# A change to a kernel

A Trainium2 kernel in raw Bass. Each change is traced through the code before it is run; then its result is given, and at the end why.

## The inputs

The reference program's inputs, by name, type and shape:

~~~text
L0_attn_x: float32 [8, 256, 128]
L0_attn_Wq: float32 [128, 128]
L0_attn_bq: float32 [128]
L0_attn_Wk: float32 [128, 128]
L0_attn_bk: float32 [128]
L0_attn_Wv: float32 [128, 128]
L0_attn_bv: float32 [128]
L0_attn_Wo: float32 [128, 128]
L0_attn_bo: float32 [128]
L0_ffn_router_w: float32 [8, 128]
L0_ffn_router_bias: float32 [8]
L0_ffn_sw1: float32 [128, 256]
L0_ffn_sw3: float32 [128, 256]
L0_ffn_sw2: float32 [256, 128]
L0_ffn_ew1: float32 [8, 128, 128]
L0_ffn_ew2: float32 [8, 128, 128]
~~~

## The kernel

This version passes the check below. Parts that the changes do not touch are left out, as marked.

~~~python
from contextlib import ExitStack
import numpy as np
import concourse.bass as bass
from concourse import mybir
F32 = mybir.dt.float32
F32R = mybir.dt.float32r
ALU = mybir.AluOpType
ACT = mybir.ActivationFunctionType
AX = mybir.AxisListType
P = 128
NB, S = 8, 256
H, HD = 16, 8
TOK = NB * S
NTILE = TOK // P
GT = 512
NG = TOK // GT
TPG = GT // P
QT = S // P
NT = 4
HPS = 4
NHALF = NB * NT * QT
NMAX = 3
NE = 8
PIECES = 16
NSH = 2
NSHARED = NG * NSH
SHARED = range(NE, NE + NSHARED)
NUNITS = NG * (NSH + NE)
NHB = 4
VW = HD + 1
ROWS = 32
COPIES = ((1, 0, 0), (0, 0, 1))
NC = 4
WARM = 10
SHIFT_D = (0, 4)
NDIRECT = 2 * NT
SCALE = float(np.float32(1.0) / np.sqrt(np.float32(HD)))
EPS = 1e-5
SPLIT = 512 + NE * P
W1, W3, E1, W2, E2, RW = 0, 256, 512, 512 + NE * P, 512 + NE * P + 256, 512 + 2 * NE * P + 256
WCOLS = RW + NE
class Slot:
    def __init__(self, s=None, m=None):
        self.s, self.m, self.pv, self.jobs = s, m, [], []
def lay_out_slots():
    slots = [Slot() for _ in range(14)]
    for n in range(12):
        slots[n + 2].m = n
    for n, job in ((0, ("first", 0)), (0, ("first", 1)), (0, ("high", 0)), (1, ("first", 2)),
                   (2, ("first", 3)), (2, ("first", 4)), (3, ("first", 5)), (4, ("first", 6)), (5, ("first", 7)), (7, ("k", 1)),
                   (8, ("v", 1)), (8, ("store", (1, 1))), (9, ("q", 1)), (9, ("store", (1, 0))), (10, ("shift", 0)),
                   (10, ("v", 0)), (11, ("k", 2)), (12, ("q", 2)), (12, ("split rw", 0))):
        slots[n].jobs.append(job)
    at, m = {}, 12
    for s in range(NHALF):
        slot = at[s] = Slot(s, m if m < NHALF else None)
        m += 1
        if s >= 2:
            slot.pv.append(s - 2)
        slots.append(slot)
    for s in range(NHALF, NHALF + NUNITS + 12):
        at[s] = Slot()
        slots.append(at[s])
    for p in (NHALF - 2, NHALF - 1):
        at[p + 2].pv.append(p)
    def put(s, *jobs):
        at[s].jobs += jobs
    put(0, ("store", (2, 1)), ("store", (2, 0)), ("load w", 0))
    put(1, ("bo", 0))
    for n in range(NG):
        put(2 + 2 * n, ("add bo", n))
    for n, job in ((2, ("v", 2)), (7, ("k", 3)), (8, ("store", (3, 1))), (15, ("q", 3)), (16, ("store", (3, 0))), (16, ("v", 3))):
        put(n, job)
    for n in range(PIECES):
        put(18 + 2 * n, ("split w", n))
    for b in range(1, NB):
        slot = next(n for n in range(len(slots)) if slots[n].m == 8 * b + 7) + 1
        slots[slot].jobs.insert(0, ("shift", b))
    route = (("route0", 1), ("sig", 2), ("route1", 3), ("route2", 4), ("route3", 6), ("rank", 8), ("route4", 9), ("den", 10),
             ("route5", 11))
    for b in range(NB - 1):
        first = 8 * (b + 1)
        for kind, n in (("norm", 2), ("attT", 3), ("wo", 5), ("y", 6), ("yT", 9)):
            put(first + n, (kind, b))
        if b < NB - 2:
            put(first + 14, ("router0", b))
            put(first + 15, ("router", b))
        if b % 2:
            for kind, n in route:
                put(first + 15 + n, (kind, b // 2))
            if b // 2 < 2:
                put(first + 32, ("combT", b // 2))
                put(first + 34, ("load gates", b // 2))
    for u in range(NUNITS):
        put(NHALF + u, ("unit", u))
        put(NHALF + u + 2, ("down", u))
    for n, job in ((2, ("norm", NB - 1)), (4, ("attT", NB - 1)), (5, ("wo", NB - 1)), (5, ("y", NB - 1)), (8, ("router0", NB - 2)),
                   (8, ("router", NB - 2)), (10, ("yT", NB - 1)), (12, ("router0", NB - 1)), (12, ("router", NB - 1)),
                   (13, ("combT", 2)), (15, ("load gates", 2)), (24, ("combT", 3)), (26, ("load gates", 3))):
        put(NHALF + n, job)
    for kind, n in route:
# ... lines 102 to 109 left out
    for slot in slots:
        slot.jobs += [("rstd2", n) for kind, n in slot.jobs if kind == "finT"]
    return slots
def group_of(u):
    if u in SHARED:
        return divmod(u - SHARED.start, NSH)
    e = u if u < NE else u - NSHARED
    return e // NE, NSH + e % NE
def first_of(g):
    return min(u for u in range(NUNITS) if group_of(u)[0] == g)
def last_of(g):
    return max(u for u in range(NUNITS) if group_of(u)[0] == g)
FIN = [(g, 0, TPG) for g in range(NG - 1)] + [(NG - 1, t, t + TPG // 2) for t in (0, TPG // 2)]
def build_layer(nc, x, x_t, w_attn, w_first, b_first, b_rows, w_ffn, out):
    ctx = ExitStack()
    with ctx:
        def sb(name, shape, dt=F32):
            return ctx.enter_context(nc.sbuf_tensor(name, shape, dt))
        def sem(name):
            return ctx.enter_context(nc.semaphore(name))
        gate_dram = nc.dram_tensor("gate_scratch", (NG, NE, GT), F32, kind="Internal").ap()
# ... lines 131 to 137 left out
        wf_hi = sb("wf_hi", [P, SPLIT], F32R)
        wf_lo = sb("wf_lo", [P, SPLIT], F32R)
        rw_parts = sb("rw_parts", [P, 2, NE], F32R)
        ident = sb("ident", [P, P])
        earlier = sb("earlier", [P, NE, NE])
        minus_half = sb("minus_half", [P, TPG])
        first_cols = sb("first_cols", [P, 4 * NT + 2])
        b1, b1_low, low_rows = first_cols[:, 0:2 * NT], first_cols[:, 2 * NT:4 * NT], first_cols[:, 4 * NT:]
        xs = sb("xs", [P, NTILE, P])
        yt_hi = sb("yt_hi", [P, TOK], F32R)
        yt_lo = sb("yt_lo", [P, TOK], F32R)
        xt = sb("xt", [P, TOK])
        qstack = sb("qstack", [P, NT, TOK], F32R)
        kstack = sb("kstack", [P, NT, TOK], F32R)
        stacks = (qstack, kstack)
        gates_mem = sb("gates_mem", [P, 2, NE * GT])
        qk = gates_mem[:, 0, 0:2 * GT].rearrange("p (i t) -> p i t", i=2)
        parts = [gates_mem[:, 1, n * 4 * GT:(n + 1) * 4 * GT].rearrange("p (i h t) -> p i h t", i=2, h=2).bitcast(F32R)
                 for n in range(2)]
        v = sb("v", [P, NTILE * H // 2, 3 * VW])
        v_parts = v[:, :, :].rearrange("p n (k w) -> p n k w", k=3)
        top = sb("top", [P, HPS, NT, QT])
        top_parts = sb("top_parts", [P, 2, HPS, 2, NT, QT], F32R)
        top_rows = sb("top_rows", [2 * NT * HPS, 2, S], F32R)
        probs_mem = sb("probs_mem", [P, 2 * HPS * QT * S])
        probs = probs_mem[:, :].rearrange("p (n j q) -> p n j q", n=2, j=HPS)
        w1 = probs_mem[:, 0:2 * NT * P].rearrange("p (t i d) -> p t i d", t=NT, i=2)
        first_high, first_raw = (probs_mem[:, 2 * NT * P + n * 4 * S:2 * NT * P + (n + 1) * 4 * S].rearrange(
            "p (n i t) -> p n i t", n=2, i=2) for n in range(2))
        att_raw = sb("att_raw", [P, 2, 2, S])
# ... lines 168 to 176 left out
        sel = sb("sel", [P, TPG, NE])
        diff = sb("diff", [P, TPG, NE, NE])
        tie = sb("tie", [P, TPG, NE, NE])
        rank = sb("rank", [P, TPG, NE])
        mask = sb("mask", [P, TPG, NE])
        picked = sb("picked", [P, TPG, NE])
        den = sb("den", [P, TPG])
        den_ok = sb("den_ok", [P, TPG])
        den_inv = sb("den_inv", [P, TPG])
        equal_share = sb("equal_share", [P, TPG])
        comb = sb("comb", [P, TPG, NE])
        comb_t = sb("comb_t", [NE, GT])
        hid = sb("hid", [P, NHB, GT])
        acc_t = xt[:, 0:GT]
        res2 = xt[:, GT:2 * GT].rearrange("p (t d) -> p t d", t=TPG)
        act_out = xt[:, 2 * GT:].rearrange("p (n t) -> p n t", n=2)
        stats2 = sb("stats2", [P, TPG, 6])
        mv2 = sb("mv2", [P, TPG, 2])
        rstd2 = sb("rstd2", [P, TPG])
        ring = [ctx.enter_context(nc.psum_tensor(f"ring{i}", [P, 512], F32)) for i in range(2)]
        max_bank = [ctx.enter_context(nc.psum_tensor(f"max_bank{i}", [P, 512], F32)) for i in range(NMAX)]
        pv_bank = ctx.enter_context(nc.psum_tensor("pv_bank", [P, 512], F32))
        misc_bank = ctx.enter_context(nc.psum_tensor("misc_bank", [P, 512], F32))
        sum_bank = ctx.enter_context(nc.psum_tensor("sum_bank", [P, 512], F32))
        first_bank = [ring[0], ring[1], pv_bank, sum_bank]
        acc_bank = [sum_bank] + max_bank
        xt_loaded = [sem(f"xt_loaded{n}") for n in range(NG + 1)]
        stack_set = sem("stack_set")
        x_loaded, wa_loaded, brow_loaded, rw_loaded, wf_loaded = (
            sem("x_loaded"), sem("wa_loaded"), sem("brow_loaded"), sem("rw_loaded"), sem("wf_loaded"))
        w1_loaded = [sem(f"w1_loaded{n}") for n in range(3)]
        first_cols_loaded = sem("first_cols_loaded")
        ident_set, earlier_set, v_ones_set = sem("ident_set"), sem("earlier_set"), sem("v_ones_set")
        first_proj, first_read, first_dve, first_pool = sem("first_proj"), sem("first_read"), sem("first_dve"), sem("first_pool")
        qk_hi_made, qk_lo_made = sem("qk_hi_made"), sem("qk_lo_made")
        stack_stored = [[sem(f"stack_stored{u}_{i}") for i in range(2)] for u in range(NG)]
        shift_loaded = [sem(f"shift_loaded{i}") for i in range(2)]
        max_scores, max_taken, top_split = sem("max_scores"), sem("max_taken"), sem("top_split")
        scores_made, probs_made, pv_made, pv_taken = sem("scores_made"), sem("probs_made"), sem("pv_made"), sem("pv_taken")
        misc_made, misc_act, misc_dve = sem("misc_made"), sem("misc_act"), sem("misc_dve")
        dve_chain, pool_chain = sem("dve_chain"), sem("pool_chain")
        xb_made, stats_made, y_made, yt_hi_made = sem("xb_made"), sem("stats_made"), sem("y_made"), sem("yt_hi_made")
        route_dve, route_pool = sem("route_dve"), sem("route_pool")
        gate_stored = sem("gate_stored")
        gates_loaded = [sem(f"gates_loaded{i}") for i in range(2)]
        rw_split, w_hi_made, w_split = sem("rw_split"), sem("w_hi_made"), sem("w_split")
        up_made, act_made, sh_read, hid_dve, down_made = (
            sem("up_made"), sem("act_made"), sem("sh_read"), sem("hid_dve"), sem("down_made"))
        acc_taken, fin_stats, fin_rstd, fin_out = sem("acc_taken"), sem("fin_stats"), sem("fin_rstd"), sem("fin_out")
        out_stored = sem("out_stored")
        slots = lay_out_slots()
        tail = next(n for n, slot in enumerate(slots) if ("unit", 0) in slot.jobs)
        first_s = next(n for n, slot in enumerate(slots) if slot.s == 0)
        TAKER = {"k": "act", "q": "act", "v": "act", "bo": "dve", "shift": "act", "norm": "dve", "attT": "act", "wo": "dve",
                 "yT": "dve", "router": "act", "combT": "act", "third": "hid", "finT": "dve"}
        def taker(u):
            return TAKER[u[0]]
        uses, bank_of, before = [], {}, {}
        latest, rotation = {}, 0
        early_bank = {("v", 1): (ring[1], 6), ("v", 0): (pv_bank, 7)}
        for n, slot in enumerate(slots):
            banks = ([misc_bank, sum_bank] if n < first_s else [misc_bank] if n < tail else [misc_bank, max_bank[2]] if n < tail + 3
                     else [misc_bank, pv_bank, max_bank[2]] if n < tail + 14 else [misc_bank, pv_bank])
            for kind, u in slot.jobs:
                use = ("third", u) if kind == "unit" and u in SHARED else (kind, u)
                if use[0] not in TAKER:
                    continue
                uses.append(use)
                if use in early_bank:
                    bank_of[use] = early_bank[use][0]
                    continue
                bank = banks[rotation % len(banks)]
                rotation += 1
                before[use], bank_of[use], latest[bank.name] = latest.get(bank.name), bank, use
# ... lines 251 to 254 left out
        for slot in slots:
# ... lines 256 to 262 left out
        def s_heads(s):
            return (0, 1) if s % 2 == 0 else (2, 3)
        def m_heads(m):
            return (2, 3) if m % 2 == 0 else (0, 1)
        def misc_of(u):
            return bank_of[u]
        def wait_hid(eng, u):
            eng.wait_ge(hid_dve, u + 1)
        def wait_taken(eng, u):
            if taker(u) == "hid":
                wait_hid(eng, u[1])
            else:
                eng.wait_ge({"act": misc_act, "dve": misc_dve}[taker(u)], taken[u])
        def wait_bank(eng, u):
            if u in early_bank:
                eng.wait_ge(first_read, early_bank[u][1])
            elif before[u] is not None:
                wait_taken(eng, before[u])
            elif bank_of[u] in max_bank:
                eng.wait_ge(max_taken, 2 * NHALF)
            elif bank_of[u] is pv_bank:
                eng.wait_ge(pv_taken, 2 * NB)
            elif bank_of[u] is sum_bank:
                eng.wait_ge(first_read, NDIRECT)
        def wait_stored(eng, u):
            for i in range(2):
                eng.wait_ge(stack_stored[u][i], 16 * len(COPIES[i]) * NT)
        def wait_first(eng, n):
            eng.wait_ge(*((first_dve, 1) if n == 0 else (first_pool, n)))
        def copy_rows(eng, u, i):
            k = staged.index(("qk"[i], u))
            eng.wait_ge(stack_set, 2)
            for c in sorted(range(len(COPIES[i])), key=lambda c: COPIES[i][c]):
                part = COPIES[i][c]
                eng.wait_ge(qk_lo_made if part else qk_hi_made, k + 1)
                for t in range(NT):
                    eng.dma_start(stacks[i][c:P:NC, t, tokens(u)].bitcast(F32),
                                  parts[u % 2][ROWS * t:ROWS * (t + 1), i, part, :].bitcast(F32)).then_inc(
                                      stack_stored[u][i], 16)
        def link(eng, chain, count, ins):
            count[0] += 1
            ins.then_inc(chain, 1)
            eng.wait_ge(chain, count[0])
        def tokens(g):
            return slice(g * GT, (g + 1) * GT)
        def tiles(g):
            return slice(g * TPG, (g + 1) * TPG)
        block = ctx.enter_context(nc.Block())
        @block.sync
        def _(sp):
# ... lines 313 to 315 left out
            for n, cols in enumerate(x_cols):
                if n == 2:
                    sp.wait_ge(first_proj, 3)
                sp.dma_start(xt[:, cols], x_t[:, cols]).then_inc(xt_loaded[n], 16)
                if n == 0:
                    sp.dma_start(first_cols[:, :], b_first).then_inc(first_cols_loaded, 16)
# ... lines 322 to 325 left out
            for slot in slots:
                for kind, n in slot.jobs:
                    if kind == "load w":
                        sp.dma_start(wf[:, :], w_ffn[:, 0:RW]).then_inc(wf_loaded, 16)
                    if kind == "load gates":
                        if n == 0:
                            sp.wait_ge(qk_lo_made, len(staged))
                        if n < 2:
                            for u in range(1, NG):
# ... lines 335 to 338 left out
                        src = gate_dram.rearrange("(o g) e t -> o g (e t)", o=1)[:, n, :]
                        sp.dma_start(gates_mem[:, n % 2, :], src.to_broadcast([P, NE * GT])).then_inc(gates_loaded[n % 2], 16)
                    if kind == "store" and n != (1, 0):
                        copy_rows(sp, *n)
# ... lines 343 to 345 left out
                    if kind == "norm2":
# ... lines 347 to 349 left out
                        sp.dma_start(outg[:, t, :], xs[:, t, :]).then_inc(out_stored, 16)
            sp.wait_ge(out_stored, 16 * len(FIN))
        @block.gpsimd
        def _(pool):
            cnt = [0]
            def chain(ins):
                link(pool, pool_chain, cnt, ins)
            chain(pool.memset(ident[:, :], 0.0))
            pool.affine_select(out=ident[:, :], in_=ident[:, :], compare_op=ALU.not_equal, fill=1.0, base=0,
                               pattern=[[-1, P]], channel_multiplier=1).then_inc(ident_set, 1)
            pool.memset(qstack[:, :, GT:].bitcast(F32), 0.0).then_inc(stack_set, 1)
            pool.memset(v_parts[:, :, 0:3:2, HD:VW], 1.0).then_inc(v_ones_set, 1)
            pool.memset(v_parts[:, :, 1, :], 0.0).then_inc(v_ones_set, 1)
# ... lines 363 to 368 left out
            for slot in slots:
                for kind, n in slot.jobs:
                    if kind == "split rw":
                        pool.wait_ge(rw_loaded, 16)
                        chain(pool.tensor_scalar(rw_parts[:, 0, :], rw[:, :], 1.0, None, ALU.mult))
                        pool.tensor_tensor(rw_parts[:, 1, :], rw[:, :], rw_parts[:, 0, :].bitcast(F32),
                                           ALU.subtract).then_inc(rw_split, 1)
                    if kind == "split w":
                        if n == 0:
                            pool.wait_ge(wf_loaded, 16)
                        c = cuts[n]
                        pool.tensor_scalar(wf_hi[:, c], wf[:, c], 1.0, None, ALU.mult).then_inc(w_hi_made, 1)
                        pool.wait_ge(w_hi_made, n + 1)
                        pool.tensor_tensor(wf_lo[:, c], wf[:, c], wf_hi[:, c].bitcast(F32), ALU.subtract).then_inc(w_split, 1)
                    if kind == "first" and n:
                        batch, t = divmod(n, NT)
# ... lines 385 to 391 left out
                    if kind in ("q", "k"):
# ... lines 393 to 397 left out
                        pool.tensor_tensor(part[:, i, 1, :], qk[:, i, :], part[:, i, 0, :].bitcast(F32),
                                           ALU.subtract).then_inc(qk_lo_made, 1)
                    if kind == "add bo":
                        if n == 0:
                            wait_taken(pool, ("bo", 0))
                            pool.wait_ge(x_loaded, 16 * NG)
                        pool.tensor_tensor(xs[:, tiles(n), :], xs[:, tiles(n), :],
                                           bo_all[:, None, :].to_broadcast([P, TPG, P]), ALU.add).then_inc(xb_made, 1)
                    if kind == "y":
                        pool.wait_ge(stats_made, n + 1)
                        chain(pool.tensor_scalar(rstd1[:, :], mv1[:, :, 1], EPS, None, ALU.add))
                        chain(pool.tensor_tensor(rstd1[:, :], rstd1[:, :], minus_half[:, 0:QT], ALU.pow))
                        for t in range(QT):
                            ins = pool.tensor_scalar(xs[:, QT * n + t, :], res1[:, t, :], mv1[:, t, 0:1],
                                                     rstd1[:, t:t + 1], ALU.subtract, ALU.mult)
                        ins.then_inc(y_made, 1)
                    if kind == "rstd2":
                        pool.wait_ge(fin_stats, n + 1)
                        t = slice(*FIN[n][1:])
                        chain(pool.tensor_scalar(rstd2[:, t], mv2[:, t, 1], EPS, None, ALU.add))
                        pool.tensor_tensor(rstd2[:, t], rstd2[:, t], minus_half[:, t], ALU.pow).then_inc(fin_rstd, 1)
                    if kind == "route0":
                        wait_taken(pool, ("router", 2 * n + 1))
                        pool.tensor_scalar(expl[:, :, :], expl[:, :, :], 1.0, None, ALU.add).then_inc(route_pool, 1)
                    if kind == "route1":
                        pool.wait_ge(route_dve, 3 * n + 1)
                        chain(pool.tensor_tensor(sel[:, :, :], sig[:, :, :],
                                                 brow[:, None, P:].to_broadcast([P, TPG, NE]), ALU.add))
                        for t in range(TPG):
                            ins = pool.tensor_tensor(diff[:, t, :, :], sel[:, t, None, :].to_broadcast([P, NE, NE]),
                                                     sel[:, t, :, None].to_broadcast([P, NE, NE]), ALU.subtract)
                        chain(ins)
                    if kind == "route2":
                        if n == 0:
# ... lines 432 to 434 left out
                    if kind == "route3":
# ... lines 436 to 438 left out
                        pool.tensor_tensor(diff[:, :, :, :], diff[:, :, :, :], tie[:, :, :, :],
                                           ALU.add).then_inc(route_pool, 1)
                    if kind == "route4":
                        pool.wait_ge(route_dve, 3 * n + 2)
                        chain(pool.tensor_scalar(mask[:, :, :], rank[:, :, :], 1.5, None, ALU.is_lt))
                        pool.tensor_tensor(picked[:, :, :], mask[:, :, :], sig[:, :, :], ALU.mult).then_inc(route_pool, 1)
                    if kind == "route5":
                        pool.wait_ge(route_dve, 3 * n + 3)
# ... lines 447 to 453 left out
                        if n:
                            pool.wait_ge(misc_made, made["combT", n - 1])
                        pool.tensor_tensor(comb[:, :, :], picked[:, :, :], mask[:, :, :], ALU.add).then_inc(route_pool, 1)
        @block.scalar
        def _(act):
# ... lines 459 to 466 left out
            for slot in slots:
                s = slot.s
                if s is not None:
# ... lines 470 to 472 left out
                    if i >= 2:
                        act.wait_ge(pv_made, 2 * (i - 1))
                    for r in range(2):
                        act.wait_ge(scores_made, 2 * s + r + 1)
                        nc.scalar.activation(probs[:, i % 2, s_heads(s)[r], :], ring_of["scores", 2 * s + r][:, :],
                                             ACT.Exp, scale=SCALE).then_inc(probs_made, 1)
                for p in slot.pv:
                    if p % 4 == 3:
                        act.wait_ge(pv_made, p + 1)
                        n = p // 4
                        if n >= 4:
                            act.wait_ge(misc_made, made["norm", n // 2 - 2])
                        nc.scalar.copy(att_raw[:, n // 2 % 2, n % 2, :], pv_bank[:, 0:S]).then_inc(pv_taken, 1)
                for kind, b in slot.jobs:
                    if TAKER.get(kind) == "act" or kind == "yT":
                        act.wait_ge(misc_made, made[kind, b])
                    if kind in TAKER:
                        misc = misc_of((kind, b))
                    if kind == "first":
                        batch, t = divmod(b, NT)
                        bank = first_bank[b % 4]
                        act.wait_ge(first_proj, b + 1)
                        if b == 0:
                            act.wait_ge(first_cols_loaded, 16)
                        if b >= 2:
                            wait_first(act, b - 2)
                        for i in range(2):
                            c = slice(i * NT + t, i * NT + t + 1)
                            if b:
                                nc.scalar.activation(first_raw[:, b % 2, i, :], bank[:, i * S:(i + 1) * S], ACT.Identity,
# ... lines 503 to 506 left out
                    if kind in ("q", "k"):
# ... lines 508 to 514 left out
                        if b >= 2:
                            act.wait_ge(qk_lo_made, staged.index((kind, b - 1)) + 1)
                        nc.scalar.activation(qk[:, i, :], misc[:, :], ACT.Identity, bias=bqkv[:, i:i + 1]).then_inc(misc_act, 1)
                    if kind == "v":
                        nc.scalar.copy(v_parts[:, b * TPG * H // 2:(b + 1) * TPG * H // 2, 0:3:2, 0:HD],
                                       misc[:, :].rearrange("p (n k d) -> p n k d", k=2, d=HD)).then_inc(misc_act, 1)
                    if kind == "shift":
                        if b >= 2:
                            act.wait_ge(shift_loaded[b % 2], 16 * (b // 2))
                        nc.scalar.copy(top_rows[:, b % 2, :], misc[0:2 * NT * HPS, 0:S]).then_inc(misc_act, 1)
                        wait_taken(act, (kind, b))
                        r = [NC * d + NC - 1 for d in SHIFT_D]
                        act.dma_start(qstack[r[0]:P:r[1] - r[0], :, b * S:(b + 1) * S].bitcast(F32),
                                      top_rows[:, b % 2, :].bitcast(F32)).then_inc(shift_loaded[b % 2], 16)
                    if kind == "attT":
                        nc.scalar.copy(att_t[:, :], misc[:, 0:S]).then_inc(misc_act, 1)
                    if kind == "yT":
                        nc.scalar.copy(yt_hi[:, b * S:(b + 1) * S], misc[:, 0:S]).then_inc(yt_hi_made, 1)
                    if kind == "router":
                        if b % 2 == 0 and b:
                            act.wait_ge(route_dve, 3 * (b // 2) - 2)
                        nc.scalar.activation(expl[:, QT * (b % 2):QT * (b % 2) + QT, :],
                                             misc[:, 0:QT * NE].rearrange("p (t e) -> p t e", e=NE), ACT.Exp,
                                             scale=-1.0).then_inc(misc_act, 1)
                    if kind == "combT":
                        if b:
                            act.wait_ge(gate_stored, 16 * b)
                        nc.scalar.copy(comb_t[:, :], misc[0:NE, :]).then_inc(misc_act, 1)
                    if kind == "unit":
                        act.wait_ge(up_made, b + 1)
# ... lines 545 to 551 left out
                    if kind == "accT":
                        g, t0, t1 = FIN[b]
                        if t0 == 0:
                            act.wait_ge(down_made, last_of(g) + 1)
                            if g:
                                act.wait_ge(misc_made, made["finT", g - 1])
                        c = slice(t0 * P, t1 * P)
                        nc.scalar.copy(acc_t[:, c], acc_bank[g][:, c]).then_inc(acc_taken, 1)
        @block.vector
        def _(dve):
            cnt = [0]
            def chain(ins):
                link(dve, dve_chain, cnt, ins)
            dve.memset(kstack[:, :, GT:].bitcast(F32), 1.0).then_inc(stack_set, 1)
            for slot in slots:
                if slot.m is not None:
# ... lines 568 to 576 left out
                    if m % 8 == 7:
# ... lines 578 to 583 left out
                        dve.scalar_tensor_tensor(out=lo, in0=tops, scalar=-1.0, in1=hi.bitcast(F32), op0=ALU.mult,
                                                 op1=ALU.subtract).then_inc(top_split, 1)
                for kind, b in slot.jobs:
                    if kind in TAKER:
# ... lines 588 to 595 left out
                    if kind == "bo":
                        dve.wait_ge(brow_loaded, 16)
                        dve.wait_ge(misc_made, made[kind, b])
                        dve.tensor_tensor(bo_all[:, :], misc[:, 0:P], brow[:, 0:P], ALU.add).then_inc(misc_dve, 1)
                    if kind == "norm":
                        dve.wait_ge(misc_made, made[kind, b])
# ... lines 602 to 604 left out
                        dve.tensor_tensor(att[:, :, :].rearrange("p t (n k d) -> p (t n) k d", k=2, d=HD), heads[:, :, :, 0:HD],
                                          rsum[:, :, :, None].to_broadcast([P, QT * H // 2, 2, HD]),
                                          ALU.mult).then_inc(misc_dve, 1)
                    if kind == "wo":
                        dve.wait_ge(misc_made, made[kind, b])
                        dve.wait_ge(xb_made, b // 2 + 1)
                        if b:
                            dve.wait_ge(y_made, b)
                        dve.tensor_tensor(res1[:, :, :], misc[:, 0:S].rearrange("p (t d) -> p t d", t=QT),
                                          xs[:, QT * b:QT * b + QT, :], ALU.add).then_inc(misc_dve, 1)
                        wait_taken(dve, (kind, b))
                        for t in range(QT):
                            ins = dve.bn_stats(stats1[:, t, :], res1[:, t, :])
                        chain(ins)
                        for t in range(QT):
                            ins = dve.bn_aggr(mv1[:, t, :], stats1[:, t, :])
                        ins.then_inc(stats_made, 1)
                    if kind == "yT":
                        dve.wait_ge(yt_hi_made, b + 1)
                        dve.tensor_tensor(yt_lo[:, b * S:(b + 1) * S], misc[:, 0:S],
                                          yt_hi[:, b * S:(b + 1) * S].bitcast(F32), ALU.subtract).then_inc(misc_dve, 1)
                    if kind == "sig":
                        dve.wait_ge(route_pool, 4 * b + 1)
                        dve.reciprocal(sig[:, :, :], expl[:, :, :]).then_inc(route_dve, 1)
                    if kind == "rank":
                        dve.wait_ge(route_pool, 4 * b + 2)
                        dve.tensor_reduce(rank[:, :, :], diff[:, :, :, :], AX.X, ALU.add).then_inc(route_dve, 1)
                    if kind == "den":
                        dve.wait_ge(route_pool, 4 * b + 3)
                        chain(dve.tensor_reduce(den[:, :], picked[:, :, :], AX.X, ALU.add))
                        chain(dve.tensor_scalar(den_inv[:, :], den[:, :], 1e-9, None, ALU.add))
                        dve.reciprocal(den_inv[:, :], den_inv[:, :]).then_inc(route_dve, 1)
                    if kind == "unit":
                        g, n = group_of(b)
                        dve.wait_ge(act_made, b + 1)
                        if b >= NHB:
                            dve.wait_ge(down_made, b - NHB + 1)
                        if n < NSH:
                            dve.scalar_tensor_tensor(out=act_out[:, b % 2, :], in0=act_out[:, b % 2, :], scalar=1.0,
                                                     in1=ring_of[kind, b][:, :], op0=ALU.add, op1=ALU.mult).then_inc(sh_read, 1)
                            dve.wait_ge(sh_read, b - SHARED.start + 1)
                            dve.scalar_tensor_tensor(out=hid[:, b % NHB, :], in0=act_out[:, b % 2, :], scalar=0.5,
                                                     in1=misc_of(("third", b))[:, :], op0=ALU.mult, op1=ALU.mult).then_inc(hid_dve, 1)
                        else:
                            dve.wait_ge(gates_loaded[g % 2], 16 * (g // 2 + 1))
                            e = n - NSH
                            dve.tensor_tensor(hid[:, b % NHB, :], act_out[:, b % 2, :], gates_mem[:, g % 2, e * GT:(e + 1) * GT],
                                              ALU.mult).then_inc(hid_dve, 1)
                    if kind == "finT":
                        g, t0, t1 = FIN[b]
                        dve.wait_ge(misc_made, made[kind, b])
                        if g and t0 == 0:
                            dve.wait_ge(fin_out, g)
                        dve.tensor_tensor(res2[:, t0:t1, :], misc[:, t0 * P:t1 * P].rearrange("p (t d) -> p t d", d=P),
                                          xs[:, g * TPG + t0:g * TPG + t1, :], ALU.add).then_inc(misc_dve, 1)
                        wait_taken(dve, (kind, b))
                        for t in range(t0, t1):
# ... lines 662 to 674 left out
        def _(pe):
            mm = nc.tensor.matmul
            def three(out_ap, w_hi, w_lo, m_hi, m_lo, first, last):
                mm(out_ap, w_lo, m_hi, start=first, stop=False)
                mm(out_ap, w_hi, m_lo, start=False, stop=False)
                return mm(out_ap, w_hi, m_hi, start=False, stop=last)
            def wait_ring(use):
                if ring_before[use] is None:
                    if ring_of[use] is sum_bank:
                        wait_taken(pe, latest[sum_bank.name])
                    return
                kind, n = ring_before[use]
                if kind == "scores":
                    pe.wait_ge(probs_made, n + 1)
                elif n in SHARED:
                    pe.wait_ge(sh_read, n - SHARED.start + 1)
                else:
                    pe.wait_ge(act_made, n + 1)
            def scores(s, r, kt):
                (b, t), j = divmod(s // 2, NT), s_heads(s)[r]
                rows, k = slice(ROWS * j, ROWS * (j + 1)), b * S + kt * P
                ins = mm(ring_of["scores", 2 * s + r][:, kt * S:(kt + 1) * S], kstack[rows, t, k:k + P],
                         qstack[rows, t, b * S:(b + 1) * S], start=True, stop=True)
                if kt == QT - 1:
                    ins.then_inc(scores_made, 1)
            def maxima(m, r, qt):
                (b, t), j = divmod(m // 2, NT), m_heads(m)[r]
                rows, q = slice(ROWS * j, ROWS * (j + 1)), b * S + qt * P
                ins = mm(max_bank[(2 * m + r) % NMAX][:, qt * S:(qt + 1) * S], qstack[rows, t, q:q + P],
                         kstack[rows, t, b * S:(b + 1) * S], start=True, stop=True)
                if qt == QT - 1:
                    ins.then_inc(max_scores, 1)
            def times_v(p):
# ... lines 708 to 716 left out
                for j in range(HPS):
                    ins = mm(pv_bank[32 * j:32 * j + 2 * VW, 0:S],
                             v[:, (QT * b + kt) * H // 2 + HPS * n + j, k * VW:(k + 2) * VW],
                             probs[:, p // 2 % 2, j, kt * S:(kt + 1) * S], start=p % 4 == 0, stop=p % 4 == 3)
                ins.then_inc(pv_made, 1)
            pe.wait_ge(ident_set, 1)
            for _ in range(WARM):
                mm(pv_bank[:, 0:P], ident[:, :], ident[:, :], start=True, stop=True)
            for slot in slots:
# ... lines 726 to 750 left out
                for kind, b in slot.jobs:
# ... lines 752 to 755 left out
                    if kind == "router0":
                        wait_bank(pe, ("router", b))
                    if kind == "first":
                        batch, t = divmod(b, NT)
                        if t == 0:
                            pe.wait_ge(xt_loaded[batch], 16)
                        if b < 3:
                            pe.wait_ge(w1_loaded[b], 16)
                        if b >= 4:
                            wait_first(pe, b - 4)
                        for i in range(2):
                            ins = mm(first_bank[b % 4][:, i * S:(i + 1) * S], w1[:, t, i, :], xt[:, batch * S:(batch + 1) * S],
                                     start=True, stop=True)
                        ins.then_inc(first_proj, 1)
                    if kind in ("q", "k"):
                        if (kind, b) == staged[0]:
                            pe.wait_ge(wa_loaded, 16)
                        if kind == "k":
                            pe.wait_ge(xt_loaded[b + 1], 16)
                        mm(misc[:, :], wa[:, "qk".index(kind), :], xt[:, tokens(b)], start=True, stop=True).then_inc(misc_made, 1)
                    if kind == "v":
                        for t in range(TPG):
                            ins = mm(misc[:, t * P:(t + 1) * P], xt[:, (b * TPG + t) * P:(b * TPG + t + 1) * P], wa[:, 2, :],
                                     start=True, stop=True)
                        ins.then_inc(misc_made, 1)
                    if kind == "bo":
                        mm(misc[:, 0:P], bqkv[:, 2:3].to_broadcast([P, P]), wa[:, 3, :], start=True, stop=True).then_inc(misc_made, 1)
                    if kind == "shift":
                        pe.wait_ge(top_split, b + 1)
                        for t in range(QT):
                            ins = nc.tensor.transpose(
                                misc[0:2 * NT * HPS, t * P:(t + 1) * P],
                                top_parts[:, b % 2, :, :, :, t].rearrange("p j n t -> p (j n t)").bitcast(F32), ident[:, :])
                        ins.then_inc(misc_made, 1)
# ... lines 790 to 801 left out
                    if kind == "wo":
                        wait_taken(pe, ("attT", b))
                        for t in range(QT):
                            ins = mm(misc[:, t * P:(t + 1) * P], att_t[:, t * P:(t + 1) * P], wa[:, 3, :],
                                     start=True, stop=True)
                        ins.then_inc(misc_made, 1)
                    if kind == "yT":
                        pe.wait_ge(y_made, b + 1)
                        for t in range(QT):
                            ins = nc.tensor.transpose(misc[:, t * P:(t + 1) * P], xs[:, QT * b + t, :], ident[:, :])
                        ins.then_inc(misc_made, 1)
                    if kind in ("router0", "router"):
                        misc, t = misc_of(("router", b)), int(kind == "router")
                        if kind == "router0":
                            pe.wait_ge(rw_split, 1)
                            wait_taken(pe, ("yT", b))
                        tok = slice((QT * b + t) * P, (QT * b + t + 1) * P)
                        ins = three(misc[:, t * NE:(t + 1) * NE], yt_hi[:, tok], yt_lo[:, tok],
                                    rw_parts[:, 0, :], rw_parts[:, 1, :], True, True)
                        if t:
                            ins.then_inc(misc_made, 1)
                    if kind == "combT":
                        pe.wait_ge(route_pool, 4 * b + 4)
                        for t in range(TPG):
                            ins = nc.tensor.transpose(misc[0:NE, t * P:(t + 1) * P], comb[:, t, :], ident[:, :])
                        ins.then_inc(misc_made, 1)
                    if kind == "unit":
                        g, n = group_of(b)
                        if b == 0:
                            pe.wait_ge(w_split, PIECES)
                        wait_taken(pe, ("yT", 2 * g + 1))
                        wait_ring((kind, b))
                        bank = ring_of[kind, b]
                        if n < NSH:
                            c = slice(W1 + n * P, W1 + (n + 1) * P)
                            three(bank[:, :], wf_hi[:, c], wf_lo[:, c], yt_hi[:, tokens(g)], yt_lo[:, tokens(g)], True, True)
                            wait_bank(pe, ("third", b))
                            c = slice(W3 + n * P, W3 + (n + 1) * P)
                            three(misc_of(("third", b))[:, :], wf_hi[:, c], wf_lo[:, c], yt_hi[:, tokens(g)],
                                  yt_lo[:, tokens(g)], True, True).then_inc(up_made, 1)
                        else:
                            c = slice(E1 + (n - NSH) * P, E1 + (n - NSH + 1) * P)
                            three(bank[:, :], wf_hi[:, c], wf_lo[:, c], yt_hi[:, tokens(g)], yt_lo[:, tokens(g)],
                                  True, True).then_inc(up_made, 1)
                    if kind == "down":
                        g, n = group_of(b)
                        if b == first_of(g):
                            if acc_bank[g] is sum_bank:
                                pe.wait_ge(probs_made, 2 * NHALF)
                            elif acc_bank[g].name in latest:
                                wait_taken(pe, latest[acc_bank[g].name])
                            if g:
                                pe.wait_ge(max_taken, 2 * NHALF)
                        wait_hid(pe, b)
                        c = W2 + n * P
# ... lines 857 to 864 left out
_ARGS = ("x", "x_t", "w_attn", "w_first", "b_first", "b_rows", "w_ffn")
def lay_out(i):
    def by_tile_group_d(w):
        return w.reshape(-1, 2, HPS, 2, HD).transpose(0, 1, 3, 2, 4).reshape(w.shape)
    def stacked(w):
        rows = np.zeros((len(w), NT, HPS, HD, NC), w.dtype)
        rows[..., 0:NC - 1] = by_tile_group_d(w).reshape(len(w), NT, HPS, HD, 1)
        return rows.reshape(len(w), NT, P)
# ... lines 873 to 887 left out
def kernel(**inputs):
    import concourse.bacc as _bacc
    from concourse.bass_utils import run_bass_kernel_spmd as _run
    nc = _bacc.Bacc("TRN2", target_bir_lowering=False, num_devices=1)
    arrays = {f"{n}_dram": np.ascontiguousarray(a) for n, a in lay_out(inputs).items()}
    args = [nc.dram_tensor(n, a.shape, mybir.dt.from_np(a.dtype), kind="ExternalInput").ap() for n, a in arrays.items()]
    args.append(nc.dram_tensor("out_dram", (NB, S, P), F32, kind="ExternalOutput").ap())
    build_layer(nc, *args)
    return _run(nc, [arrays], core_ids=[0]).results[0]["out_dram"]
~~~

## The check

Each version is built for the chip and then run in the instruction-level simulator with its race detector on. The run must end, and the outputs must be finite and agree with the reference within bounds. A version can fail by a data race, a semaphore race, a deadlock, NaN or inf, wrong values, a read of memory that it has not written, or a refusal by the build. The simulator fills memory that was never written with NaN and refuses most reads of bytes that still belong to an earlier tile.

## Change 1, to the kernel above

~~~diff
--- before.py
+++ after.py
@@ -66,15 +66,15 @@
     def put(s, *jobs):
         at[s].jobs += jobs
     put(0, ("store", (2, 1)), ("store", (2, 0)), ("load w", 0))
-    put(1, ("bo", 0))
+    put(3, ("bo", 0))
     for n in range(NG):
-        put(2 + 2 * n, ("add bo", n))
-    for n, job in ((2, ("v", 2)), (7, ("k", 3)), (8, ("store", (3, 1))), (15, ("q", 3)), (16, ("store", (3, 0))), (16, ("v", 3))):
+        put(4 + 2 * n, ("add bo", n))
+    for n, job in ((0, ("v", 2)), (1, ("v", 3)), (7, ("k", 3)), (8, ("store", (3, 1))), (15, ("q", 3)), (16, ("store", (3, 0)))):
         put(n, job)
     for n in range(PIECES):
         put(18 + 2 * n, ("split w", n))
     for b in range(1, NB):
-        slot = next(n for n in range(len(slots)) if slots[n].m == 8 * b + 7) + 1
+        slot = next(n for n in range(len(slots)) if slots[n].m == 8 * b + 7) + 2
         slots[slot].jobs.insert(0, ("shift", b))
     route = (("route0", 1), ("sig", 2), ("route1", 3), ("route2", 4), ("route3", 6), ("rank", 8), ("route4", 9), ("den", 10),
              ("route5", 11))
@@ -147,6 +147,7 @@
         yt_hi = sb("yt_hi", [P, TOK], F32R)
         yt_lo = sb("yt_lo", [P, TOK], F32R)
         xt = sb("xt", [P, TOK])
+        yt_raw = sb("yt_raw", [P, 2, S])
         qstack = sb("qstack", [P, NT, TOK], F32R)
         kstack = sb("kstack", [P, NT, TOK], F32R)
         stacks = (qstack, kstack)
@@ -186,7 +187,7 @@
         equal_share = sb("equal_share", [P, TPG])
         comb = sb("comb", [P, TPG, NE])
         comb_t = sb("comb_t", [NE, GT])
-        hid = sb("hid", [P, NHB, GT])
+        hid = probs_mem[:, 0:NHB * GT].rearrange("p (n t) -> p n t", n=NHB)
         acc_t = xt[:, 0:GT]
         res2 = xt[:, GT:2 * GT].rearrange("p (t d) -> p t d", t=TPG)
         act_out = xt[:, 2 * GT:].rearrange("p (n t) -> p n t", n=2)
@@ -215,7 +216,7 @@
         scores_made, probs_made, pv_made, pv_taken = sem("scores_made"), sem("probs_made"), sem("pv_made"), sem("pv_taken")
         misc_made, misc_act, misc_dve = sem("misc_made"), sem("misc_act"), sem("misc_dve")
         dve_chain, pool_chain = sem("dve_chain"), sem("pool_chain")
-        xb_made, stats_made, y_made, yt_hi_made = sem("xb_made"), sem("stats_made"), sem("y_made"), sem("yt_hi_made")
+        xb_made, stats_made, y_made, yt_made = sem("xb_made"), sem("stats_made"), sem("y_made"), sem("yt_made")
         route_dve, route_pool = sem("route_dve"), sem("route_pool")
         gate_stored = sem("gate_stored")
         gates_loaded = [sem(f"gates_loaded{i}") for i in range(2)]
@@ -228,7 +229,7 @@
         tail = next(n for n, slot in enumerate(slots) if ("unit", 0) in slot.jobs)
         first_s = next(n for n, slot in enumerate(slots) if slot.s == 0)
         TAKER = {"k": "act", "q": "act", "v": "act", "bo": "dve", "shift": "act", "norm": "dve", "attT": "act", "wo": "dve",
-                 "yT": "dve", "router": "act", "combT": "act", "third": "hid", "finT": "dve"}
+                 "yT": "act", "router": "act", "combT": "act", "third": "hid", "finT": "dve"}
         def taker(u):
             return TAKER[u[0]]
         uses, bank_of, before = [], {}, {}
@@ -411,6 +412,11 @@
                             ins = pool.tensor_scalar(xs[:, QT * n + t, :], res1[:, t, :], mv1[:, t, 0:1],
                                                      rstd1[:, t:t + 1], ALU.subtract, ALU.mult)
                         ins.then_inc(y_made, 1)
+                    if kind == "yT":
+                        wait_taken(pool, (kind, n))
+                        c = slice(n * S, (n + 1) * S)
+                        chain(pool.tensor_scalar(yt_hi[:, c], yt_raw[:, n % 2, :], 1.0, None, ALU.mult))
+                        pool.tensor_tensor(yt_lo[:, c], yt_raw[:, n % 2, :], yt_hi[:, c].bitcast(F32), ALU.subtract).then_inc(yt_made, 1)
                     if kind == "rstd2":
                         pool.wait_ge(fin_stats, n + 1)
                         t = slice(*FIN[n][1:])
@@ -484,7 +490,7 @@
                             act.wait_ge(misc_made, made["norm", n // 2 - 2])
                         nc.scalar.copy(att_raw[:, n // 2 % 2, n % 2, :], pv_bank[:, 0:S]).then_inc(pv_taken, 1)
                 for kind, b in slot.jobs:
-                    if TAKER.get(kind) == "act" or kind == "yT":
+                    if TAKER.get(kind) == "act":
                         act.wait_ge(misc_made, made[kind, b])
                     if kind in TAKER:
                         misc = misc_of((kind, b))
@@ -529,7 +535,9 @@
                     if kind == "attT":
                         nc.scalar.copy(att_t[:, :], misc[:, 0:S]).then_inc(misc_act, 1)
                     if kind == "yT":
-                        nc.scalar.copy(yt_hi[:, b * S:(b + 1) * S], misc[:, 0:S]).then_inc(yt_hi_made, 1)
+                        if b >= 2:
+                            act.wait_ge(yt_made, b - 1)
+                        nc.scalar.copy(yt_raw[:, b % 2, :], misc[:, 0:S]).then_inc(misc_act, 1)
                     if kind == "router":
                         if b % 2 == 0 and b:
                             act.wait_ge(route_dve, 3 * (b // 2) - 2)
@@ -619,10 +627,6 @@
                         for t in range(QT):
                             ins = dve.bn_aggr(mv1[:, t, :], stats1[:, t, :])
                         ins.then_inc(stats_made, 1)
-                    if kind == "yT":
-                        dve.wait_ge(yt_hi_made, b + 1)
-                        dve.tensor_tensor(yt_lo[:, b * S:(b + 1) * S], misc[:, 0:S],
-                                          yt_hi[:, b * S:(b + 1) * S].bitcast(F32), ALU.subtract).then_inc(misc_dve, 1)
                     if kind == "sig":
                         dve.wait_ge(route_pool, 4 * b + 1)
                         dve.reciprocal(sig[:, :, :], expl[:, :, :]).then_inc(route_dve, 1)
@@ -637,6 +641,8 @@
                     if kind == "unit":
                         g, n = group_of(b)
                         dve.wait_ge(act_made, b + 1)
+                        if b == 0:
+                            dve.wait_ge(pv_made, NHALF - 2)
                         if b >= NHB:
                             dve.wait_ge(down_made, b - NHB + 1)
                         if n < NSH:
@@ -774,6 +780,7 @@
                             pe.wait_ge(xt_loaded[b + 1], 16)
                         mm(misc[:, :], wa[:, "qk".index(kind), :], xt[:, tokens(b)], start=True, stop=True).then_inc(misc_made, 1)
                     if kind == "v":
+                        pe.wait_ge(xt_loaded[b + 1], 16)
                         for t in range(TPG):
                             ins = mm(misc[:, t * P:(t + 1) * P], xt[:, (b * TPG + t) * P:(b * TPG + t + 1) * P], wa[:, 2, :],
                                      start=True, stop=True)
@@ -814,7 +821,7 @@
                         misc, t = misc_of(("router", b)), int(kind == "router")
                         if kind == "router0":
                             pe.wait_ge(rw_split, 1)
-                            wait_taken(pe, ("yT", b))
+                            pe.wait_ge(yt_made, b + 1)
                         tok = slice((QT * b + t) * P, (QT * b + t + 1) * P)
                         ins = three(misc[:, t * NE:(t + 1) * NE], yt_hi[:, tok], yt_lo[:, tok],
                                     rw_parts[:, 0, :], rw_parts[:, 1, :], True, True)
@@ -829,7 +836,7 @@
                         g, n = group_of(b)
                         if b == 0:
                             pe.wait_ge(w_split, PIECES)
-                        wait_taken(pe, ("yT", 2 * g + 1))
+                        pe.wait_ge(yt_made, 2 * g + 2)
                         wait_ring((kind, b))
                         bank = ring_of[kind, b]
                         if n < NSH:
~~~

### Trace

1. The hunks in order.
- `lay_out_slots`: "bo" moves from s=1 to 3, "add bo" to 4+2n, v 2 from s=2 to 0, v 3 from s=16 to 1, and shift b one slot later.
- `yt_raw` [P,2,S] F32 is new in SBUF.
- `hid` becomes `probs_mem[:, 0:2048]` instead of its own 8 KiB.
- `yt_hi_made` is replaced by `yt_made`.
- The taker of yT changes from "dve" to "act".
- Pool gains a yT job that writes `yt_hi` and `yt_lo` from `yt_raw`.
- ACT yT writes `yt_raw`, waits on `yt_made`, and increments `misc_act`.
- The DVE yT block is removed, including its wait on `yt_hi_made` and its `misc_dve` increment.
- DVE unit 0 gains a wait on `pv_made` for 62.
- PE "v" gains a wait on `xt_loaded[b + 1]`.
- router0 and unit wait on `yt_made` instead of on the taker of yT.

2. Space. `hid` frees 4*512*4 = 8192 bytes per partition and `yt_raw` takes 2*256*4 = 2048. The total shrinks by 6 KiB.

3. Does `hid` overlap live probabilities? `probs_mem` has 2*4*2*256 = 4096 elements per partition, and `probs[:, 0]` is elements 0..2047, exactly the region of `hid`. times_v reads `probs[:, p // 2 % 2, j, ...]`. For p=60 and 61, p//2=30 and the half is 0; for p=62 and 63, p//2=31 and the half is 1. Each times_v(p) ends with one `ins.then_inc(pv_made, 1)`, which agrees with ACT's `act.wait_ge(pv_made, p + 1)`. `dve.wait_ge(pv_made, NHALF - 2)` asks for 62, so p=0..61 are done. The Skill's TensorE page states that matmuls start and complete in program order, so the count covers every earlier half-0 read.

4. Could an Exp still write half 0? ACT's wait `pv_made, 2 * (i - 1)` fits i=s//2. Then s=60 and 61 write half 0 and s=62 and 63 write half 1. PE read the former in p=60 and 61, after `probs_made`, so the wait in DVE also orders DVE after those writes. The older tenants, `w1` and `first_high`, share these bytes with the first Exp outputs, which precede the same wait. The wait stands only at b=0, but unit 0 is DVE's first `hid` write, and later ones follow on that queue.

5. Can that wait hang? p=61 is in slot s=63 and unit 0 is at s=64. PE's p=61 needs `probs_made`, which ACT supplies without needing unit 0. PE's `down` 0 at s=66 waits for `hid_dve`, later than p=61. No cycle closes. Reuse of the four slots is still held by `dve.wait_ge(down_made, b - NHB + 1)`: b=4 waits for 1, and b=23 waits for 20.

6. yT in PSUM. PE transposes `xs` into misc and increments `misc_made`; ACT waits through `TAKER.get(kind) == "act"`, copies, and increments `misc_act`. `uses` is built in slot and job order and ACT walks the same lists, so the increment lands at yT's position among the act users. The lines that compute `taken` and `made` are left out; the printed callers index them by use, and `wait_taken` picks its semaphore by taker, which now names ACT. The bank's only reader is ACT, so releasing it on `misc_act` frees it after the whole read.

7. `yt_raw` reuse. b=0 and 1 write halves 0 and 1 with no wait, into new bytes. b=2 waits for `yt_made` 1, which is Pool's end of yT 0. b=7 waits for 6, the end of yT 5. Pool reads after `wait_taken(pool, (kind, n))`. The first tensor_scalar is followed by `chain`'s wait before `yt_hi` is read, which also meets the rule that Pool instructions do not order themselves. Both operands are SBUF, as GpSimd requires, and the F32R outputs follow the same form as `wf_hi` and `wf_lo`.

8. PE readers of `yt_hi` and `yt_lo`. router0 b waits for b+1. Unit g waits for 2g+2: units 0..7 need 2, units 8 and 9 need 2, units 14 and 15 need 8. The increment sits on the `yt_lo` instruction, after the chained `yt_hi` one, so both halves are covered.

9. Does Pool reach yT in time? yT 0 is at s=17 and router0 0 is at s=22. In the tail yT 7 is at s=74, router0 7 at 76, and unit 14 at 78. Slot 74 for Pool holds route5 2 first: it needs `route_dve` 9 from den at s=73 and combT 1 at s=64. den needs route4 at s=72. DVE's unit 8 at s=72 needs `down_made` 5, and down 4 is at s=70. Nothing there waits for yT 7. ACT's yT 7 follows unit 10, whose up matmuls PE issues before yT in the same slot. No cycle is visible.

10. What did the removed DVE block also order? DVE learned there that the transposes had read `xs`. The later norm2 overwrites `xs` tiles, but DVE's finT waits on `misc_made, made[kind, b]`, a later PE increment. PE completes in order, so the old transposes are covered. PE's router and unit reads do not depend on the removed wait.

11. v moves. v 2 at s=0 and v 3 at s=1 read xt[:, 1024:2048]. `k` b already uses `xt_loaded[b + 1]`, but k 3 is at s=7, after v 3. Does v 3 read unloaded columns? The new wait on `xt_loaded[4]` precedes it. SP issues all of x_cols before its slot loop, held only by `first_proj` 3, so the wait can be met. The index stays within NG+1=5 semaphores. ACT writes columns 0:HD of parts 0 and 2, disjoint from both Pool memsets.

12. bo. PE and DVE process it at s=3; Pool's add bo 0 at s=4 waits for its taker. wo 0 at s=13 needs `xb_made` 1, and wo 6 needs 4, while add bo 3 is at s=10. The order is met.

13. shift. m = slot-2, so m=8b+7 is slot 8b+9 and shift b sits at slot 8b+11, which is s=8b-3: 5 for b=1, 53 for b=7. Scores of batch b start at s=8b. Would PE issue those scores before the shift? The lines that schedule scores are left out; three banks (the two of `ring` and `sum_bank`) at two scores per s leave no room for three slots of lead. The shift still waits on `top_split` b+1, so batch b's maxima have read the row before ACT's DMA. `top_rows` reuse stays on `shift_loaded`. In slot s=13 the order is shift 2, wo 0; PE's wo waits only for attT and its bank, so it is served.

14. Bank rotation. No use crosses first_s or the tail, so the count entering the tail is unchanged and tail banks keep their sequence. PE waits for each `before` through `wait_taken`, which now selects `misc_act` for yT. `latest` for `max_bank[2]` works the same way.

15. Weighing. No printed step shows a fault. The riskiest new access is DVE's write of `hid` over `probs[:, 0]`, closed by `dve.wait_ge(pv_made, NHALF - 2)` with 62 matching p=61 exactly. Residual risk lies in left-out lines: the score lead against the later shift, and `taken`. The forecast is a pass.

Verdict before the run: it passes the check (chance of passing: 88 in 100).

### Result

The version passed the check.

## Why change 1 passed

A near version failed with a data race:

~~~text
RaceCondition: Single-core race (core 0)
READ(xt) without proper synchronization with prior op WRITE(xt) that updates xt_loaded4 to 16, but this READ only waited on xt_loaded4 >= 0. The prior op is SDMA packets on HWDGE queue of SP (qSPDynamicHW) engines 0,1,2,3,4,5,6,7,8,9,10,11,12,13,14,15 (#6 on engine 0).
Prior Instruction I-59 :  SP DMACopy out=[dt.float32@xt_set+1536:[[2048, 128], [1, 512]]] in=[dt.float32@x_t_dram_set+1536:[[2048, 128], [1, 512]]] queue=qSPDynamicHW mode=Copy oob_is_err=True cce_op=AluOpType.bypass single_packet=False ant_dge_precooked=True  update:S[xt_loaded4]+=16
[cut]
~~~

From that version to this one:

~~~diff
--- before.py
+++ after.py
@@ -781,4 +781,5 @@
                         mm(misc[:, :], wa[:, "qk".index(kind), :], xt[:, tokens(b)], start=True, stop=True).then_inc(misc_made, 1)
                     if kind == "v":
+                        pe.wait_ge(xt_loaded[b + 1], 16)
                         for t in range(TPG):
                             ins = mm(misc[:, t * P:(t + 1) * P], xt[:, (b * TPG + t) * P:(b * TPG + t + 1) * P], wa[:, 2, :],
~~~

The easiest place to break is the move of `("v", 3)` from s=16 to s=1. Its four matmuls read `xt[:, (b * TPG + t) * P:...]`, columns 1536 to 2047 for b=3. Before the change, `k` 3 at s=7 ran first on PE and waited in `pe.wait_ge(xt_loaded[b + 1], 16)`, so `v` 3 at s=16 was covered by queue order. After the move `v` 3 precedes `k` 3, and that cover is gone. The added wait in the `v` branch, `xt_loaded[4]` at 16 for b=3, restores it.

The near version differs only by that line. Its message names the write I-59, a DMA to `xt_set+1536` for 512 columns that updates `xt_loaded4`, and says the read waited only for 0. The reader is not printed; likely it is a matmul of `v` 3, since `v` 2 at s=0 follows `k` 2, which waits on `xt_loaded[3]`.

The deciding rule comes from the message: a read needs proper synchronization with the DMA that wrote the bytes, here a wait on its semaphore. The Trainium skill's DMA page agrees: only the full 16 means all the data landed.

The other exposed access, `hid` over `probs[:, 0]`, is held by `dve.wait_ge(pv_made, NHALF - 2)`: 62 covers p=60 and 61, the last readers of half 0. A version without that wait was not run.

The trace in hindsight. The forecast was right. Step 11 decided it: it asked "Does v 3 read unloaded columns?" and closed it with the new wait, which is the near version's one missing line. Step 15 ranked the `hid` overlay as riskiest; steps 3 and 4 close that with 62 recounted correctly. 

Step 13 rested on a guess about the unprinted scores schedule, that three banks "leave no room for three slots of lead", and step 6 on the unprinted lines that fill `taken` and `made`. Steps 3 and 4 also lean on partly printed `times_v` and Exp lines. The pass settles those doubts for the simulator: no race, hang or wrong value arose from the later shift, the new taker of `yT` or the overlay. It settles nothing about the chip.

To carry over. When a job moves earlier on an engine's queue, find which earlier job's wait used to cover its DMA-loaded operand. If that job now comes later and no other wait covers the load, the moved job needs its own wait on the load's full count, as `v` 3 does on `xt_loaded[4]`.
